# A change to a kernel

A Trainium2 kernel in raw Bass. Each change is traced through the code before it is run; then its result is given, and at the end why.

## The inputs

From the reference program:

~~~python
kernel_name = 'mk_seq_postln_d2_jaxref_r8_1ad02a'
~~~

The reference program's inputs, by name, type and shape:

~~~text
L0_attn_x: float32 [4, 512, 256]
L0_attn_Wq: float32 [256, 256]
L0_attn_Wk: float32 [256, 256]
L0_attn_Wv: float32 [256, 256]
L0_attn_Wo: float32 [256, 256]
L0_attn_Wb: float32 [256, 16]
L0_ffn_amp_w: float32 [256, 256]
L0_ffn_amp_b: float32 [256]
L0_ffn_ph_w: float32 [256, 256]
L0_ffn_ph_b: float32 [256]
L0_ffn_ent_w: float32 [2, 256, 1024]
L0_ffn_ent_b: float32 [2, 1024]
L0_ffn_ent_pw: float32 [2, 1024, 256]
L0_ffn_ent_pb: float32 [2, 256]
L0_ffn_path_w: float32 [2, 2, 256, 256]
L0_ffn_path_b: float32 [2, 2, 256]
L0_ffn_phase: float32 [2, 2, 256]
L0_ffn_ln3_g: float32 [2, 256]
L0_ffn_ln3_b: float32 [2, 256]
L0_ffn_ln4_g: float32 [2, 256]
L0_ffn_ln4_b: float32 [2, 256]
L1_attn_c_attn_w: float32 [288, 256]
L1_attn_c_attn_b: float32 [288]
L1_attn_c_proj_w: float32 [256, 256]
L1_attn_c_proj_b: float32 [256]
L1_ffn_Wg: float32 [256, 8]
L1_ffn_W: float32 [8, 256, 256]
L1_ffn_b: float32 [8, 256]
~~~

## The kernel

This version passes the check below. Parts that the changes do not touch are left out, as marked.

~~~python
import itertools
from contextlib import ExitStack
import numpy as np
import concourse.bass as bass
from concourse import mybir
ALU = mybir.AluOpType
ACT = mybir.ActivationFunctionType
AX = mybir.AxisListType
F32 = mybir.dt.float32
BF16 = mybir.dt.bfloat16
I32 = mybir.dt.int32
P = 128
B, N, D, H = 4, 512, 256, 16
HD = D // H
# ... lines 15 to 22 left out
SCALE = HD ** -0.5
# ... lines 24 to 43 left out
def phase_qkv(nc, g):
    with ExitStack() as ctx:
# ... lines 46 to 64 left out
        ps = g.ps
# ... lines 66 to 93 left out
        def _(act):
# ... lines 95 to 114 left out
            def exp(q):
                be = g.beta[:, q * G4:(q + 1) * G4, :]
                act.wait_ge(v_sb, (q + 1) * G4)
                nc.scalar.activation(be, be, ACT.Exp, scale=-1.0).then_inc(bexp, 1)
# ... lines 119 to 290 left out
    ps = g.ps
# ... lines 292 to 309 left out
        tmp = sb("update", [P, 64 * H2])
# ... lines 311 to 493 left out
                c = s // 2
                for f in range(2):
                    if s:
                        pe.wait_ge(is_ok[f], s)
                    for q in range(2):
                        for j in range(4):
                            r = slice(SLOT * j, SLOT * j + SLOT)
                            last = nc.tensor.matmul(ps[:, 4 * f + j, WB * q:WB * (q + 1)], UW[r, 2 * f + q, c, :], IS[r, f, q, :, :].rearrange("p b e -> p (b e)"), start=True, stop=True)
                    last.then_inc(vn_ps[f], 1)
                if s + 1 < NB2:
                    for f in range(2):
                        pe.wait_ge(vn_ok[f], s + 1)
                        for q in range(2):
                            for j in range(4):
                                last = nc.tensor.matmul(ps[SLOT * j:SLOT * j + SLOT, 4 * f, 2 * WB + WB * q:2 * WB + WB * (q + 1)], g.KBP[:, c, 4 * (2 * f + q) + j, :],
                                                        VA[:, s % NV, f, j, q, :, :].rearrange("p b e -> p (b e)"), start=True, stop=True)
                        last.then_inc(su_ps[f], 1)
        @block.vector
        def _(dve):
            def state(s, f):
                dve.wait_ge(su_ps[f], s)
                if s > 1:
                    dve.wait_ge(is_ok[f], s - 1)
                st = IS[:, f, :, :, :].rearrange("p q b e -> p (q b e)")
                nc.vector.scalar_tensor_tensor(out=st, in0=ps[:, 4 * f, 2 * WB:4 * WB], scalar=eye[:, HD:HD + 1], in1=st, op0=ALU.mult, op1=ALU.add).then_inc(is_ok[f], 1)
            for s in range(NB2):
                for f in range(2):
                    if s:
                        state(s, f)
                for f in range(2):
                    dve.wait_ge(vn_ps[f], s + 1)
                    if s >= NV:
                        dve.wait_ge(vc_ok, B * ((s - NV) // 2 + 1))
                    nc.vector.tensor_tensor(VA[:, s % NV, f, :, :, :, :].rearrange("p j q b e -> p j q (b e)"), ps[:, 4 * f:4 * f + 4, 0:2 * WB].rearrange("p j (q n) -> p j q n", q=2),
                                            bcast(own[:, s % 2, :], [[0, 4], [0, 2], [1, WB]]), ALU.mult).then_inc(vn_ok[f], 1)
        @block.scalar
        def _(act):
            for i in range(2):
                heads_stored(act, g, i)
            act.wait_ge(ones_ok, 1)
            load_heads(act, g, 1)
        @block.gpsimd
        def _(pool):
            def chunk(c):
                for f in range(2):
                    pool.wait_ge(vn_ok[f], 2 * c + 2)
                if c >= 2:
                    pool.wait_ge(vc_out[c % 2], 16 * B * (c // 2))
                for b in range(B):
                    r = slice(R * b, R * b + R)
                    out = VC[r, c % 2, :, 0:HD].rearrange("p (f q j) e -> p f j q e", f=2, q=2)
                    for f in range(2):
                        v0, v1 = (VA[r, (2 * c + i) % NV, f, :, :, b, :] for i in range(2))
                        last = nc.gpsimd.tensor_tensor(out[:, f, :, :, :], v0, v1, ALU.add)
                        if f == 1:
                            last.then_inc(vc_ok, 1)
            nc.gpsimd.memset(g.KS[:, :, :, :], 1.0).then_inc(ones_ok, 1)
            for i in range(2):
                heads_stored(pool, g, i)
            pool.wait_ge(ones_ok, 1)
            for c in range(NT):
                chunk(c)
                if c in (6, 8):
                    x = c - 6
                    pool.dma_start(g.QS[:, 0, x:x + 2, :], g.heads_d[0].rearrange("p (x b n) -> p x b n", x=HG, b=B)[:, x:x + 2, 0, :]).then_inc(g.heads_ld[0], 16)
                if 10 <= c < 14:
                    load_keys(pool, g, 0, c - 10)
        @block.sync
        def _(sp):
            sp.dma_start(g.maskq[:, :], g.maskq_d).then_inc(mask_ld, 16)
            for c in range(NT):
                for b in range(B):
                    sp.wait_ge(vc_ok, B * c + b + 1)
                    sp.dma_start(g.VN[R * (c % 4):R * (c % 4) + R, b, c // 4, :], VC[R * b:R * b + R, c % 2, :, :].rearrange("p h e -> p (h e)")).then_inc(vc_out[c % 2], 16)
            for i in range(2):
                sp.wait_ge(vc_out[i], 16 * B * NT // 2)
            sp.wait_ge(mask_ld, 16)
KEYS = [[(0, 0)], [(1, 512), (3, 896)], [(2, 1024)]]
SPAN = [(0, 512), (512, 512), (1024, 256)]
ROWS = [[(3, 0)], [(1, 0)], [(1, 0)], [(3, 0)], [(2, 0), (0, 384)], [(2, 0), (0, 384)]]
# ... lines 574 to 585 stand in the diff
    return [(n // UNITS, ROW_SEQ[n % UNITS])] if n < UNITS * NGRP else []
SCORE_AT, ROW_AT = {}, {}
for _n in range(LEAD):
    for _i in range(2):
        ROW_AT[_n // UNITS, ROW_SEQ[_n % UNITS], _i] = len(ROW_AT)
    if _n == UNITS - 1:
        ROW_AT[0, UNITS, 0] = len(ROW_AT)
# ... lines 593 to 600 stand in the diff
            ROW_AT[_G + 1, UNITS, 0] = len(ROW_AT)
        for _x, _t in enumerate(PV_TURNS):
            if _t[0] == _k and _G:
                SCORE_AT[_G - 1, UNITS, _x] = len(SCORE_AT)
for _x in range(len(PV_TURNS)):
    SCORE_AT[NGRP - 1, UNITS, _x] = len(SCORE_AT)
def load_heads(eng, g, b):
    eng.dma_start(g.QS[:, b % g.NS, :, :], g.heads_d[0].rearrange("p (x b n) -> p x b n", x=HG, b=B)[:, :, b, :]).then_inc(g.heads_ld[b], 16)
    for j in range(4):
        load_keys(eng, g, b, j)
def load_keys(eng, g, b, j):
    r = slice(SLOT * j + HD, SLOT * j + 2 * HD)
    eng.dma_start(g.KS[r, b % g.NS, :, :], g.heads_d[1, r].rearrange("p (x b n) -> p x b n", x=HG, b=B)[:, :, b, :]).then_inc(g.heads_ld[b], 16)
def phase_attention(nc, g, name, OT, QT, KT, streamed, max_row, va):
    with ExitStack() as ctx:
        sb = lambda n, s, d=F32: ctx.enter_context(nc.sbuf_tensor(f"{name}_{n}", s, d))
        sem = semaphores(nc, ctx, f"{name}_")
        ps = g.ps
        PT = sb("probs", [P, 2, 4, PTW])
        QM = sb("q_and_max", [P, 2, N])
        mx = sb("neg_max_rows", [P, 2, 4, P])
        junk = sb("masked_scores", [P, 4, N], BF16)
        zero_ok, row_ps, row_ok = sem("max_rows_zeroed"), sem("score_rows_psum"), sem("score_rows_read")
# ... lines 624 to 630 stand in the diff
        def _(sp):
            if streamed:
                for b in range(g.NS, B):
                    sp.wait_ge(e_ps, 2 * UNITS * HG * (b - g.NS + 1))
                    load_heads(sp, g, b)
                    if b == g.NS:
                        load_early_ffn_weights(sp, g)
        @block.tensor
# ... lines 639 to 651 stand in the diff
                if part == len(KEYS[u // 2]) - 1:
                    mm.then_inc(e_ps, 1)
            def rows(G, u, i, part):
                b, gq, j = G // HG, G % HG, 2 * (u % 2) + i
                if part == 0:
                    if ROW_AT[G, u, i] >= 4:
                        pe.wait_ge(row_ok, ROW_AT[G, u, i] - 3)
                    if streamed and u == ROW_SEQ[0] and i == 0 and gq == 0:
                        pe.wait_ge(g.heads_ld[b], 16 * (5 if b else 6))
                t, o = ROWS[u][part]
                w = (t + 1) * P
                r = slice(SLOT * j, SLOT * j + SLOT)
                mm = nc.tensor.matmul(ps[:, row_bank(G, u, i), o:o + w], QT(b, gq)[r, t * P:(t + 1) * P], KT(b, gq)[r, 0:w], start=True, stop=True)
                if part == len(ROWS[u]) - 1:
                    mm.then_inc(row_ps, 1)
            def maxT(G):
                pe.wait_ge(row_ok, max(ROW_AT[G, UNITS, 0] - 3, ROW_AT[G, ROW_SEQ[-1], 1] + 1))
                for t in range(4):
                    last = nc.tensor.transpose(ps[:, row_bank(G, UNITS, 0), t * P:(t + 1) * P], mx[:, G % 2, t, :], g.idf[:, :])
                last.then_inc(row_ps, 1)
            def pv(G, x):
                b, gq = G // HG, G % HG
                _, q0, q1 = PV_TURNS[x]
                pe.wait_ge(p_ok, 2 * UNITS * G + 2 * PV_NEEDS[x])
                pe.wait_ge(x_ok, SCORE_AT[G, UNITS, x] - 3)
                blocks = [kb for kb in range(4) if kb * P < q1]
                for kb in blocks:
                    lo = max(q0, kb * P)
                    o = PT_AT[kb] - kb * P
                    for j in range(4):
                        last = nc.tensor.matmul(ps[SLOT * j:SLOT * j + SLOT, e_bank(G, UNITS, x), lo:q1], va(b, kb, 4 * gq + j), PT[:, G % 2, j, o + lo:o + q1],
                                                start=(kb == 0), stop=(kb == blocks[-1]))
                last.then_inc(pv_ok, 1)
            def step(S, row):
                for part in range(2):
                    for i in range(2):
                        for G, u in S:
                            if part < len(KEYS[u // 2]):
                                scoresT(G, u, i, part)
                        for G, u in row:
                            if part < len(ROWS[u]):
                                rows(G, u, i, part)
            pe.wait_ge(zero_ok, 1)
            for n in range(LEAD):
                step([], row_unit(n))
                if n == UNITS - 1:
                    maxT(0)
            for G in range(NGRP):
                for k in range(UNITS):
                    step([(G, SCORE_ORDER[k])], row_unit(LEAD + UNITS * G + k))
                    if k == MAXT_AT and G + 1 < NGRP:
                        maxT(G + 1)
                    for x, turn in enumerate(PV_TURNS):
                        if turn[0] == k and G:
                            pv(G - 1, x)
            for x in range(len(PV_TURNS)):
                pv(NGRP - 1, x)
        @block.vector
        def _(dve):
            nc.vector.memset(mx[:, :, :, :], 0.0).then_inc(zero_ok, 1)
            dve.wait_ge(zero_ok, 1)
            for n, (G, u, i) in enumerate(ROW_AT):
                b, gq = G // HG, G % HG
                dve.wait_ge(row_ps, n + 1)
                if u < UNITS:
                    c = SLOT * (2 * (u % 2) + i) + max_row
                    for t, o in ROWS[u]:
                        w = (t + 1) * P
                        last = nc.vector.tensor_tensor_reduce(out=junk[:, n % 4, o:o + w], in0=ps[:, row_bank(G, u, i), o:o + w], in1=g.maskq[:, N - w:N], scale=-1.0,
                                                              scalar=3.0e38, op0=ALU.add, op1=ALU.min, accum_out=mx[:, G % 2, t, c:c + 1])
                    last.then_inc(row_ok, 1)
                else:
                    if G >= 2:
                        dve.wait_ge(e_ps, 2 * UNITS * (G - 1))
                    nc.vector.tensor_tensor(QM[:, G % 2, :], QT(b, gq), ps[:, row_bank(G, UNITS, 0), :], ALU.add).then_inc(row_ok, 1)
        @block.scalar
        def _(act):
# ... lines 729 to 741 stand in the diff
                    nc.scalar.copy(OT[:, gq, q0 // R:q1 // R, R * b:R * b + R], ps[:, e_bank(G, UNITS, i), q0:q1].rearrange("p (c i) -> p c i", i=R)).then_inc(x_ok, 1)
        @block.gpsimd
        def _(pool):
            for G in range(NGRP):
# ... lines 746 to 752 stand in the diff
class LayerNorm:
    def __init__(self, nc, ctx, name, eps):
        self.nc = nc
        sb = lambda n, s: ctx.enter_context(nc.sbuf_tensor(f"{name}_{n}", s, F32))
        sem = semaphores(nc, ctx, f"{name}_")
        self.eps = eps
        self.st, self.mv, self.sd, self.rs = sb("stats", [P, 4, 6]), sb("mean_var", [P, 4, 2]), sb("std", [P, 4, 1]), sb("rstd", [P, 4, 1])
        self.nm, self.nm_ok = sb("neg_mean_rstd", [P, 4, 1]), sem("neg_mean_rstd_ok")
        self.st_ok, self.mv_ok, self.sd_ok, self.rs_ok, self.y_ok = sem("stats_ok"), sem("mean_var_ok"), sem("std_ok"), sem("rstd_ok"), sem("normalized")
    def stats(self, dve, n, x):
        nc, s = self.nc, n % 4
        if n >= 4:
            dve.wait_ge(self.y_ok, n - 3)
        nc.vector.bn_stats(self.st[:, s, :], x).then_inc(self.st_ok, 1)
    def mean_var(self, dve, n):
        dve.wait_ge(self.st_ok, n + 1)
        self.nc.vector.bn_aggr(self.mv[:, n % 4, :], self.st[:, n % 4, :]).then_inc(self.mv_ok, 1)
    def std(self, act, n):
        act.wait_ge(self.mv_ok, n + 1)
        if n >= 4:
            act.wait_ge(self.rs_ok, n - 3)
        self.nc.scalar.activation(self.sd[:, n % 4, :], self.mv[:, n % 4, 1:2], ACT.Sqrt, bias=self.eps).then_inc(self.sd_ok, 1)
    def rstd(self, dve, n):
        dve.wait_ge(self.sd_ok, n + 1)
        self.nc.vector.reciprocal(self.rs[:, n % 4, :], self.sd[:, n % 4, :]).then_inc(self.rs_ok, 1)
    def shift(self, dve, n):
        s = n % 4
        dve.wait_ge(self.rs_ok, n + 1)
        self.nc.vector.scalar_tensor_tensor(out=self.nm[:, s, :], in0=self.mv[:, s, 0:1], scalar=-1.0, in1=self.rs[:, s, :],
                                            op0=ALU.mult, op1=ALU.mult).then_inc(self.nm_ok, 1)
    def apply_act(self, act, n, out, x):
        s = n % 4
        act.wait_ge(self.nm_ok, n + 1)
        self.nc.scalar.activation(out, x, ACT.Identity, scale=self.rs[:, s, :], bias=self.nm[:, s, :]).then_inc(self.y_ok, 1)
    def apply(self, dve, n, out, x):
        s = n % 4
        dve.wait_ge(self.rs_ok, n + 1)
        self.nc.vector.tensor_scalar(out, x, self.mv[:, s, 0:1], self.rs[:, s, :], ALU.subtract, ALU.mult).then_inc(self.y_ok, 1)
def phase_out_proj(nc, g, OT):
    with ExitStack() as ctx:
        sb = lambda n, s, d=F32: ctx.enter_context(nc.sbuf_tensor(f"l1p_{n}", s, d))
        sem = semaphores(nc, ctx, "l1p_")
        ps = g.ps
        W, bias = g.cpT, g.cpb
        rec, on, onT = sb("inv_sum", [P, 2, H]), sb("heads", [P, 2, D]), sb("headsT", [P, 2, KD, P])
        o_ps, rec_ok, on_ok, t_ps, t_sb, y_ps, u_ok, b_ok = (sem("rows_psum"), sem("inv_sum_ok"), sem("heads_ok"), sem("headsT_psum"), sem("headsT_sbuf"),
                                                           sem("proj_psum"), sem("residual_added"), sem("bias_added"))
        zero, zero_ok = sb("zeros", [P, ZW]), sem("zeros_ok")
        gate_ld, x_ps, x_sb = sem("gate_loaded"), sem("xT_psum"), sem("xT_sbuf")
        ln = LayerNorm(nc, ctx, "l1p", g.eps[:, 0:1])
        block = ctx.enter_context(nc.Block())
        LAG = 7
        @block.sync
        def _(sp):
            sp.dma_start(g.Wg[:, :, :], g.d["L1_ffn_Wg"].rearrange("(k p) n -> p k n", p=P)).then_inc(gate_ld, 16)
            sp.wait_ge(zero_ok, 1)
            for i in range(NZERO):
                sp.dma_start(bass.AP(tensor=g.sorted_d.tensor, offset=g.sorted_d.offset + i * P * ZW, ap=[[ZW, P], [1, ZW]]), zero[:, :]).then_inc(g.zero_st, 16)
            sp.dma_start(g.route[:, :], g.route_d).then_inc(g.route_ld, 16)
            sp.dma_start(g.be[:, :], g.d["L1_ffn_b"]).then_inc(g.we_ld, 16)
            for e in range(E):
                sp.dma_start(g.We[:, :, e, :], g.d["L1_ffn_W"][e].rearrange("(k p) n -> p k n", p=P)).then_inc(g.we_ld, 16)
            sp.wait_ge(gate_ld, 16)
            sp.wait_ge(g.zero_st, 16 * NZERO)
        @block.tensor
        def _(pe):
            def rows(c):
                if c >= 2:
                    pe.wait_ge(on_ok, c - 1)
                for q in range(HG):
                    last = nc.tensor.transpose(ps[:, c % 2, q * P:(q + 1) * P], OT[:, q, c, :], g.idf[:, :])
                last.then_inc(o_ps, 1)
            def headsT(c):
                pe.wait_ge(on_ok, c + 1)
                if c >= 2:
                    pe.wait_ge(t_sb, c - 1)
                for k in range(KD):
                    last = nc.tensor.transpose(ps[:, 2 + c % 2, k * P:(k + 1) * P], on[:, c % 2, k * P:(k + 1) * P], g.idf[:, :])
                last.then_inc(t_ps, 1)
            def project(c):
# ... lines 833 to 867 left out
        def _(dve):
            def heads(c):
# ... lines 870 to 881 left out
            for c in range(NT + 4):
                if c < NT:
                    heads(c)
# ... lines 885 to 942 left out
def phase_proj_weights(nc, g, OT):
    KF = 4 * D // P
    with ExitStack() as ctx:
        sb = lambda n, s, d=F32: ctx.enter_context(nc.sbuf_tensor(f"l0p_{n}", s, d))
        sem = semaphores(nc, ctx, "l0p_")
        ps = g.ps
        W = sb("wo", [P, KD, D])
        rec, on, onT = sb("inv_sum", [P, 2, H]), sb("heads", [P, 2, D]), sb("headsT", [P, 2, KD, P])
# ... lines 951 to 1161 left out
        def _(dve):
            def heads(c):
# ... lines 1164 to 1170 left out
            def tile(c):
# ... lines 1172 to 1176 left out
                if c < NT:
                    heads(c)
# ... lines 1179 to 1408 left out
def phase_ffn(nc, g):
    with ExitStack() as ctx:
        sb = lambda n, s, d=F32: ctx.enter_context(nc.sbuf_tensor(f"ffn_{n}", s, d))
        sem = semaphores(nc, ctx, f"ffn_")
        ps = g.ps
# ... lines 1414 to 1419 left out
        S, sT = sb("deviations", [P, NT, SLOT]), sb("deviationsT", [P, 2, P])
# ... lines 1421 to 1525 left out
        def _(act):
# ... lines 1527 to 1561 left out
            def sine(q):
# ... lines 1563 to 1565 left out
                nc.scalar.activation(Z[:, gs, D:], Z[:, gs, D:], ACT.Sin, scale=-PI, bias=pih[:, 0:1]).then_inc(sn_ok, 1)
            def squares(c):
                b = 4 + 2 * (c % 2)
                act.wait_ge(m_ps, c + 1)
                for s, src in enumerate((ps[:, b, 0:D], ps[:, b, D:2 * D], ps[:, b + 1, 0:D])):
# ... lines 1571 to 1574 left out
                    nc.scalar.activation(junk[:, s, :], src, ACT.Square, scale=1.0 / 16, accum_out=nrm[:, c, s:s + 1]).then_inc(sq_ok, 1)
# ... lines 1576 to 1578 left out
            def last_std(c):
                act.wait_ge(y_ps, c + 1)
                nc.scalar.activation(junk[:, 3, :], ps[:, y_bank(c), 0:D], ACT.Square, scale=1.0 / 16, accum_out=nrm[:, c, 3:4]).then_inc(y_sq, 1)
# ... lines 1582 to 1759 left out
        ps = g.ps
        q_ps, q_sb, v_ps, v_ok, one = sem("qT_psum"), sem("qT_sbuf"), sem("v_psum"), sem("v_ok"), sem("ones")
# ... lines 1762 to 1799 left out
def phase_moe(nc, g):
    with ExitStack() as ctx:
        sb = lambda n, s, d=F32: ctx.enter_context(nc.sbuf_tensor(f"moe_{n}", s, d))
        sem = semaphores(nc, ctx, f"moe_")
        ps = g.ps
        We, be, XR, rt = g.We, g.be, g.XR, g.route
        lim, below, tile_no, row_no, before = (rt[:, ROUTE[i]:ROUTE[i + 1]] for i in range(5))
# ... lines 1807 to 1816 left out
        xs, row = sb("sorted_rows", [P, NTS, XW]), sb("row_int", [P, NTS], I32)
# ... lines 1818 to 1884 left out
        def _(act):
            act.wait_ge(gt, 3)
            nc.scalar.activation(pr[:, :, :], lg[:, :, :], ACT.Exp).then_inc(ex_ok, 1)
# ... lines 1888 to 1989 left out
def program(nc, g, upto=99):
    with ExitStack() as ctx:
        sb = lambda n, s, d=F32: ctx.enter_context(nc.sbuf_tensor(n, s, d))
        g.ps = ctx.enter_context(nc.psum_tensor("psum", [P, 8, 512], F32))
# ... lines 1994 to 2023 left out
        part = lambda i: g.rows32k[:, late[i]:late[i + 1]]
        g.xT1 = part(0).rearrange("p (k b n) -> p k b n", k=KD, b=B)
        g.wq = part(1).rearrange("p (k x j e) -> p k x j e", k=KD, x=HG + 1, j=4)
        g.cpT, g.VA1 = part(2).rearrange("p (k n) -> p k n", k=KD), part(3).rearrange("p (t e) -> p t e", e=2 * HD)
# ... lines 2028 to 2109 left out
~~~

## The check

Each version is built for the chip and then run in the instruction-level simulator with its race detector on. The run must end, and the outputs must be finite and agree with the reference within bounds. A version can fail by a data race, a semaphore race, a deadlock, NaN or inf, wrong values, a read of memory that it has not written, or a refusal by the build. The simulator fills memory that was never written with NaN and refuses most reads of bytes that still belong to an earlier tile.

## Change 1, to the kernel above

~~~diff
--- before.py
+++ after.py
@@ -574,12 +574,11 @@
 UNITS = 6
 PTW = 1280
 PT_AT = [0, 512, 1024, 896]
-SCORE_ORDER = [4, 3, 2, 5, 0, 1]
-ROW_SEQ = [2, 5, 4, 1, 0, 3]
-ONE_BANK = ()
-PV_TURNS = [(2, 0, 256), (5, 256, 512)]
+SCORE_ORDER = [0, 1, 2, 3, 4, 5]
+ROW_SEQ = [0, 1, 2, 3, 4, 5]
+PV_TURNS = [(1, 0, 256), (3, 256, 512)]
 LEAD = 9
-MAXT_AT = 3
+MAXT_AT = 4
 SCORE_POS = {u: i for i, u in enumerate(SCORE_ORDER)}
 PV_NEEDS = [max(SCORE_POS[u] for u in range(UNITS) for kb, _ in KEYS[u // 2] if kb * P < q1) + 1 for _, q0, q1 in PV_TURNS]
 def row_unit(n):
@@ -593,8 +592,7 @@
 for _G in range(NGRP):
     for _k in range(UNITS):
         for _i in range(2):
-            if _i == 0 or SCORE_ORDER[_k] not in ONE_BANK:
-                SCORE_AT[_G, SCORE_ORDER[_k], _i] = len(SCORE_AT)
+            SCORE_AT[_G, SCORE_ORDER[_k], _i] = len(SCORE_AT)
             for _H, _u in row_unit(LEAD + UNITS * _G + _k):
                 ROW_AT[_H, _u, _i] = len(ROW_AT)
         if _k == MAXT_AT and _G + 1 < NGRP:
@@ -624,7 +622,7 @@
         e_ps, x_ok, p_ok, pv_ok = sem("scoresT_psum"), sem("score_bank_read"), sem("masked_probs"), sem("pv_done")
         block = ctx.enter_context(nc.Block())
         def e_bank(G, u, i):
-            return SCORE_AT[G, u, 0 if u in ONE_BANK else i] % 4
+            return SCORE_AT[G, u, i] % 4
         def row_bank(G, u, i):
             return 4 + ROW_AT[G, u, i] % 4
         @block.sync
@@ -639,13 +637,13 @@
         def _(pe):
             def scoresT(G, u, i, part):
                 b, gq, j = G // HG, G % HG, 2 * (u % 2) + i
-                if part == 0 and (G, u, i) in SCORE_AT:
+                if part == 0:
                     if SCORE_AT[G, u, i] >= 4:
                         pe.wait_ge(x_ok, SCORE_AT[G, u, i] - 3)
                     if u == SCORE_ORDER[0] and i == 0:
                         pe.wait_ge(row_ok, ROW_AT[G, UNITS, 0] + 1)
                 kb, o = KEYS[u // 2][part]
-                o -= SPAN[u // 2][0] - (i * SPAN[u // 2][1] if u in ONE_BANK else 0)
+                o -= SPAN[u // 2][0]
                 w = N - kb * P
                 r = slice(SLOT * j, SLOT * j + SLOT)
                 mm = nc.tensor.matmul(ps[:, e_bank(G, u, i), o:o + w], KT(b, gq)[r, kb * P:(kb + 1) * P], QM[r, G % 2, kb * P:N], start=True, stop=True)
@@ -729,13 +727,11 @@
             for n, (G, u, i) in enumerate(SCORE_AT):
                 b, gq = G // HG, G % HG
                 if u < UNITS:
-                    heads = 2 if u in ONE_BANK else 1
-                    act.wait_ge(e_ps, 2 * UNITS * G + 2 * SCORE_POS[u] + i + heads)
+                    act.wait_ge(e_ps, 2 * UNITS * G + 2 * SCORE_POS[u] + i + 1)
                     if u == SCORE_ORDER[0] and i == 0 and G >= 2:
                         act.wait_ge(pv_ok, len(PV_TURNS) * (G - 1))
                     o, w = SPAN[u // 2]
-                    h = 2 * (u % 2) + i
-                    nc.scalar.activation(PT[:, G % 2, h:h + heads, o:o + w], ps[:, e_bank(G, u, i), 0:heads * w].rearrange("p (h n) -> p h n", h=heads), ACT.Exp, scale=SCALE).then_inc(x_ok, 1)
+                    nc.scalar.activation(PT[:, G % 2, 2 * (u % 2) + i, o:o + w], ps[:, e_bank(G, u, i), 0:w], ACT.Exp, scale=SCALE).then_inc(x_ok, 1)
                 else:
                     _, q0, q1 = PV_TURNS[i]
                     act.wait_ge(pv_ok, len(PV_TURNS) * G + i + 1)
@@ -746,7 +742,7 @@
                 for u in SCORE_ORDER:
                     for part, (kb, o) in enumerate(KEYS[u // 2]):
                         if part == 0:
-                            pool.wait_ge(x_ok, SCORE_AT[G, u, 0 if u in ONE_BANK else 1] + 1)
+                            pool.wait_ge(x_ok, SCORE_AT[G, u, 1] + 1)
                         d = PT[:, G % 2, 2 * (u % 2):2 * (u % 2) + 2, o:o + P]
                         last = nc.gpsimd.affine_select(out=d, in_=d, pattern=[[0, 2], [1, P]], compare_op=ALU.is_ge, fill=0.0, base=0, channel_multiplier=-1)
                     last.then_inc(p_ok, 2)
~~~

### Trace

1. The hunks in order.
   - Constants: SCORE_ORDER and ROW_SEQ become 0..5, ONE_BANK disappears, PV_TURNS move to k=1 and k=3, and MAXT_AT goes from 3 to 4. This alters SCORE_AT, ROW_AT, SCORE_POS, PV_NEEDS, and so the PSUM banks and all counts.
   - SCORE_AT loop: every (G,u,i) gets an entry.
   - `e_bank`: uses i directly, banks 0-3.
   - `scoresT`: the wait guard is only `part == 0`, and o loses its ONE_BANK term.
   - ACT: waits on e_ps with `+ i + 1`, one head of PT per exp.
   - Pool: waits on x_ok for entry i=1.

2. Is a removed name still used? ONE_BANK was `()`. Its printed uses are the table loop, `e_bank`, two in `scoresT`, the `heads` and PT lines on ACT, and the pool wait. Every one is replaced. With the empty tuple, the old expressions reduce to the new ones: heads was 1, h was 2*(u%2)+i, and every i had an entry. Only the constants change behaviour.

3. Shapes. The exp output `PT[:, G % 2, 2 * (u % 2) + i, o:o + w]` is [128, w], and its input `ps[:, e_bank, 0:w]` is the same, with w = 512, 512, 256. Units 2 and 3 fill their bank with kb1 at 0:384 and kb3 at 896-512=384, width 128, which is exactly 512. Units 4 and 5 write kb2 at 0:256 and read 256. No unwritten column is read. ScalarE reads fp32 PSUM and writes SBUF, which is legal.

4. SCORE_AT by hand. G=0 has entries 0..11, with no pv. In G=1, k0 is 12,13; k1 is 14,15; pv(0,0) is 16; k2 is 17,18; k3 is 19,20; pv(0,1) is 21; k4 is 22,23; k5 is 24,25. Later groups repeat with 14 entries, and group 15's two pv entries close the table. PE emits the step for k, then pv where `turn[0] == k and G`, in the same order. ACT enumerates the same dict.

5. Do the e_ps counts match? For a two-part unit, the increment sits on part 1, i=0 then i=1. For a one-part unit it is on part 0, i=0 then i=1. Steps do not overlap in issue, and matmuls complete in program order according to the Trainium skill's TensorE page. So increment 12G+2*pos+i+1 belongs to (G,u,i), as ACT waits.

6. Bank reuse. Entry n waits for `x_ok` at n-3, meaning entries 0..n-4 have been read. For pv(0,0), entry 16 in bank 0 waits for 13, so entry 12 has been read. The following scoresT at entry 17 waits for 14. Entry 20, also in bank 0, waits for x_ok 17, the pv copy of entry 16. Two heads of one unit have consecutive entries, hence different banks, so the different row tiles never share a bank while in flight.

7. PV_NEEDS. For q1=256, kb0 and kb1 need units 0..3, whose largest position is 3, giving 4. For q1=512 it is 6. Thus pv(G,0) waits for p_ok 12G+8 and pv(G,1) for 12G+12. Pool runs SCORE_ORDER and adds 2 per unit, so after unit 3 the count is 12G+8. Pool waited for x_ok of entry i=1, which follows i=0 on ACT. Thus unmasked columns are ordered as well, through ACT, pool and PE.
   Does pv(G,0) touch kb2 or kb3? `blocks` is [0, 1], reading kb0 columns 0:256 and kb1's queries 128:256. It does not.

8. Is PT overwritten early? ACT at (G,0,0) with G≥2 waits for `pv_ok` 2(G-1), so both turns of G-2 have finished. Unit 0 with i=0 is first under the new order. For G=2 that is pv_ok 2, issued at G=1, k=1 and k=3.

9. Can PE and ACT block each other? pv(G-1,0) at k=1 needs entry n-4, the exp (G,0,0). That exp needs pvs only to G-2, already issued, and its e_ps. p_ok 12(G-1)+8 needs exps of group G-1, already issued. At k=3, pv(G-1,1) needs p_ok 12G, again all from G-1, and entry n-4 is (G,2,0), which follows the copy of pv(G-1,0), already issued. At the tail, pv(15,0) needs p_ok 188 and pv(15,1) 192, pool's final total. No cycle appears.

10. ROW_AT by hand. n=0..5 give 0..11, maxT(0) is 12, n=6..8 give 13..18. In G=0, k=0..4 give group 1's units 3,4,5 and group 2's units 0,1 as 19..28; maxT(1) is 29; k=5 is 30,31. Group G+1's last row unit is n=6G+11, at k=2, before maxT at k=4. The last, n=95, falls at G=14, k=2; maxT(15) is at G=14, k=4. PE's `maxT` wait includes `ROW_AT[G, ROW_SEQ[-1], 1] + 1`, so mx is complete.

11. Does moving maxT later let group G+2's rows damage mx? At k=3 and 4, before maxT(G+1), DVE writes mx[G%2], while maxT(G+1) reads mx[(G+1)%2]. The old reader, maxT(G), is older on PE, and DVE's row_ps wait lies beyond its increment. Group G+3's rows start at G+1, k=3, after maxT(G+1). No overlap.

12. QM and row banks. DVE writing QM for G waits for e_ps 12(G-1), so scoresT of G-2 is done; maxT(G) runs at G-1, k=4, when those matmuls have been issued. The k=5 rows at m+1, m+2 (m being maxT's entry) wait for row_ok m-2 and m-1, not for QM. The next group's first scoresT waits for row_ok m+1, after one step. Entry 30 in bank 4+2 waits for row_ok 27, its prior user being 26. junk[n%4] reuse is ordered by that same chain. rows with two parts write 0:384 and 384:512, which is disjoint.

13. Row coverage under the new sequence: even units 0,2,4 give t=3,1,{2,0}; odd 1,3,5 give 1,3,{2,0}. All four t are present per head.

14. Loads. The heads_ld wait stands at `u == ROW_SEQ[0]`, now unit 0, i=0, the first row matmul of the group. LEAD is unchanged, so rows of b start at n=24b as before; g.NS is in unseen lines. The reload waits for e_ps 48(b-NS+1), by which time those groups' scoresT, earlier rows and QM additions have finished. If NS is 2, b=2's load needs groups 0..3 and its rows begin at G=6, k=3: no cycle.

15. The change amounts to a consistent reordering whose tables drive every engine. The riskiest new access is the earlier pv(G-1,0) read of PT at k=1, closed by `pe.wait_ge(p_ok, 2 * UNITS * G + 2 * PV_NEEDS[x])` with PV_NEEDS recomputed to 4. No fault was found; a pass is forecast.

Verdict before the run: it passes the check (chance of passing: 95 in 100).

### Result

The version passed the check. It also gave the right result on a Trainium2 chip.

## Why change 1 passed

A near version failed with a data race:

~~~text
PsumBankConflict: PSUM bank conflict (core 0): PE WRITE(psum) and the earlier PE WRITE(psum) both use PSUM bank 0, partitions 0-31, and nothing orders them: the earlier instruction is PE instruction #1799 and engine PE is only synchronized with PE instructions through #1788. PSUM collision: two Tensor Engine matmuls from different row tiles (stationary operands at SBUF partitions 0 and 32, tiling mode 32x128) write the same PSUM bank quadrant (partitions 0-127 and 0-127) without ordering. The PE array runs different row tiles of one tiling mode concurrently; on trn2 this is NRT error 1004 (PSUM_COLLISION) at 4 or more fp32 columns per matmul and silently wrong sums at 1-2 columns.
[cut]
~~~

From that version to this one (the hunks that bear on the fault; 2 others are left out):

~~~diff
--- before.py
+++ after.py
@@ -577,8 +577,7 @@
 SCORE_ORDER = [0, 1, 2, 3, 4, 5]
 ROW_SEQ = [0, 1, 2, 3, 4, 5]
-ONE_BANK = (4, 5)
 PV_TURNS = [(1, 0, 256), (3, 256, 512)]
 LEAD = 9
-MAXT_AT = 3
+MAXT_AT = 4
 SCORE_POS = {u: i for i, u in enumerate(SCORE_ORDER)}
 PV_NEEDS = [max(SCORE_POS[u] for u in range(UNITS) for kb, _ in KEYS[u // 2] if kb * P < q1) + 1 for _, q0, q1 in PV_TURNS]
@@ -594,6 +593,5 @@
     for _k in range(UNITS):
         for _i in range(2):
-            if _i == 0 or SCORE_ORDER[_k] not in ONE_BANK:
-                SCORE_AT[_G, SCORE_ORDER[_k], _i] = len(SCORE_AT)
+            SCORE_AT[_G, SCORE_ORDER[_k], _i] = len(SCORE_AT)
             for _H, _u in row_unit(LEAD + UNITS * _G + _k):
                 ROW_AT[_H, _u, _i] = len(ROW_AT)
@@ -625,5 +623,5 @@
         block = ctx.enter_context(nc.Block())
         def e_bank(G, u, i):
-            return SCORE_AT[G, u, 0 if u in ONE_BANK else i] % 4
+            return SCORE_AT[G, u, i] % 4
         def row_bank(G, u, i):
             return 4 + ROW_AT[G, u, i] % 4
@@ -640,5 +638,5 @@
             def scoresT(G, u, i, part):
                 b, gq, j = G // HG, G % HG, 2 * (u % 2) + i
-                if part == 0 and (G, u, i) in SCORE_AT:
+                if part == 0:
                     if SCORE_AT[G, u, i] >= 4:
                         pe.wait_ge(x_ok, SCORE_AT[G, u, i] - 3)
@@ -646,5 +644,5 @@
                         pe.wait_ge(row_ok, ROW_AT[G, UNITS, 0] + 1)
                 kb, o = KEYS[u // 2][part]
-                o -= SPAN[u // 2][0] - (i * SPAN[u // 2][1] if u in ONE_BANK else 0)
+                o -= SPAN[u // 2][0]
                 w = N - kb * P
                 r = slice(SLOT * j, SLOT * j + SLOT)
~~~

The easiest place to break is two heads of one unit, `scoresT` with i=0 and i=1. They use stationary slices at different row offsets (`SLOT * j`, j = `2 * (u % 2) + i`) and are issued with no wait on the first matmul. What keeps them apart is `SCORE_AT[_G, SCORE_ORDER[_k], _i] = len(SCORE_AT)` for every i, with `return SCORE_AT[G, u, i] % 4`: the two entries are consecutive, so the banks differ. When a bank is reused, `pe.wait_ge(x_ok, SCORE_AT[G, u, i] - 3)` waits for ACT to have read its previous entry, and ACT had waited for that entry's matmuls.

The near version had `ONE_BANK = (4, 5)`. Both heads of those units shared one entry, `o` put the second at column 256, and the guard `(G, u, i) in SCORE_AT` skipped the second head's wait. Its message names PE writes to bank 0 from SBUF partitions 0 and 32: likely the two heads of unit 4, j=0 and j=1. Disjoint columns do not help. The PSUM page states the rule and the message repeats it: different row tiles of one tiling mode must not write one bank quadrant unordered. The kernel before this change had the sharing code too, but `ONE_BANK = ()` disabled it. The move of `MAXT_AT` does not separate these two writes; that edit alone was not run.

The trace in hindsight. The forecast was right. Step 6 decided it, with consecutive entries, different banks and the x_ok wait on reuse; step 2 showed that the old kernel never shared a bank. One false step: step 2 lists "two in `scoresT`" and the "PT lines on ACT" as uses of ONE_BANK. The name stands once in `scoresT`, in the `o -=` line (the guard tests SCORE_AT), and on ACT only in the `heads` line. The conclusion survives. Steps 4 and 9 (group 15 as the last) and steps 10 and 14 (n=95, 24 row units per b) rest on NGRP and HG, whose lines are left out; step 14 also guesses NS. The pass settles the doubts on deadlock and PT, QM and mx reuse for this build.

To carry over. When a change alters which PSUM bank each small-K matmul writes, check that matmuls from different row tiles of one tiling mode that write the same quadrant get different banks, or a completion wait or an explicit drain between them; disjoint columns are not enough.
